# A change to a kernel

A Trainium2 kernel in raw Bass. Each change is traced through the code before it is run; then its result is given, and at the end why.

## The inputs

The reference program's inputs, by name, type and shape:

~~~text
x: float32 [4, 256, 256]
ctx_2048: float32 [4, 64, 256]
mask_BxS2_ik0: int32 [4, 64]
mask_Bx1xSxS2_ff0: float32 [4, 1, 256, 64]
mask_BxS2_bf1: bool [4, 64]
L0_xattn_q_w: float32 [256, 256]
L0_xattn_q_b: float32 [256]
L0_xattn_kv_w: float32 [256, 512]
L0_xattn_kv_b: float32 [512]
L0_xattn_out_w: float32 [256, 256]
L0_xattn_out_b: float32 [256]
L0_xattn_postnorm_w: float32 [256]
L0_xattn_mlp_w1: float32 [256, 1024]
L0_xattn_mlp_b1: float32 [1024]
L0_xattn_mlp_w2: float32 [1024, 256]
L0_xattn_mlp_b2: float32 [256]
L1_xattn_Wq: float32 [256, 256]
L1_xattn_bq: float32 [256]
L1_xattn_Wk: float32 [256, 64]
L1_xattn_bk: float32 [64]
L1_xattn_Wv: float32 [256, 64]
L1_xattn_bv: float32 [64]
L1_xattn_Wo: float32 [256, 256]
L1_xattn_bo: float32 [256]
L1_xattn_gamma: float32 [256]
L1_xattn_beta: float32 [256]
L2_xattn_ln1_scale: float32 [256]
L2_xattn_ln1_offset: float32 [256]
L2_xattn_wq1: float32 [256, 2048]
L2_xattn_bq1: float32 [2048]
L2_xattn_wk1: float32 [256, 2048]
L2_xattn_bk1: float32 [2048]
L2_xattn_wv1: float32 [256, 2048]
L2_xattn_bv1: float32 [2048]
L2_xattn_wo1: float32 [2048, 256]
L2_xattn_bo1: float32 [256]
L2_xattn_bias_k1: float32 [1, 1, 16, 128]
L2_xattn_bias_v1: float32 [1, 1, 16, 128]
L2_xattn_ln2_scale: float32 [256]
L2_xattn_ln2_offset: float32 [256]
L2_xattn_wq2: float32 [256, 2048]
L2_xattn_bq2: float32 [2048]
L2_xattn_wk2: float32 [256, 2048]
L2_xattn_bk2: float32 [2048]
L2_xattn_wv2: float32 [256, 2048]
L2_xattn_bv2: float32 [2048]
L2_xattn_wo2: float32 [2048, 256]
L2_xattn_bo2: float32 [256]
L2_xattn_bias_k2: float32 [1, 1, 16, 128]
L2_xattn_bias_v2: float32 [1, 1, 16, 128]
L2_xattn_ln_mlp_scale: float32 [256]
L2_xattn_ln_mlp_offset: float32 [256]
L2_xattn_w_fc1: float32 [256, 1024]
L2_xattn_b_fc1: float32 [1024]
L2_xattn_w_fc2: float32 [1024, 256]
L2_xattn_b_fc2: float32 [256]
L3_xattn_ln1_w: float32 [256]
L3_xattn_ln1_b: float32 [256]
L3_xattn_q_w: float32 [256, 256]
L3_xattn_q_b: float32 [256]
L3_xattn_k_w: float32 [256, 256]
L3_xattn_k_b: float32 [256]
L3_xattn_v_w: float32 [256, 256]
L3_xattn_v_b: float32 [256]
L3_xattn_cproj_w: float32 [256, 256]
L3_xattn_cproj_b: float32 [256]
L3_xattn_ln2_w: float32 [256]
L3_xattn_ln2_b: float32 [256]
L3_xattn_fc_w: float32 [256, 1024]
L3_xattn_fc_b: float32 [1024]
L3_xattn_proj_w: float32 [1024, 256]
L3_xattn_proj_b: float32 [256]
~~~

## The kernel

This version passes the check below. Parts that the changes do not touch are left out, as marked.

~~~python
from contextlib import ExitStack
import concourse.bass as bass
from concourse import mybir
P = 128
B, S, D, T = 4, 256, 256, 64
NQ = B * S // P
NC = D // P
F = 4 * D
NF = F // P
H0 = 16
H2, DH2 = 16, 128
NK2 = B * T + 1
KEYS0 = S + T
GROUP = 4
DIRECT = 4
TURN_AT = ((10, 14), (4, 6))
STACKS0 = 3
ROWS0 = 49
NEG0 = -1.0e30
NEG3 = -3.4028234663852886e38
SCORES, TURNS = (0, 1), (2,)
ATTENDED, SIDE = (0,), (1,)
ALU = mybir.AluOpType
ACT = mybir.ActivationFunctionType
AX = mybir.AxisListType.X
# ... lines 26 to 29 left out
COLUMNS = [
# ... lines 31 to 40 left out
ROWS = ["L0_out_b", "L0_mlp_b2", "L1_bo", "L1_gamma", "L1_beta", "L2_bo1", "L2_bo2", "L2_b_fc2",
        "L3_cproj_b", "L3_proj_b"]
def column_table():
    at, n = {}, 0
    for name, k in COLUMNS:
        if n // P != (n + k - 1) // P:
            n = -(-n // P) * P
        at[name] = (n, k)
        n += k
    return at
class Ring:
    def __init__(self, filled, drained):
        self.filled, self.drained = filled, drained
        self.uses = [0] * len(filled)
        self.owed = [0] * len(filled)
        self.order = list(range(len(filled)))
        self.tiles = {}
    def take(self, key, drains=1, among=(0, 1, 2)):
        s = next(x for x in self.order if x in among)
        before = self.owed[s]
        self.order.remove(s)
        self.order.append(s)
        self.uses[s] += 1
        self.owed[s] += drains
        self.tiles[key] = (s, self.uses[s], self.owed[s])
        return s, before
    def slot(self, key):
        return self.tiles[key][0]
    def full(self, key):
        s, n, _ = self.tiles[key]
        return self.filled[s], n
    def empty(self, key):
        s, _, n = self.tiles[key]
        return self.drained[s], n
def build(nc, t, out):
    ctx = ExitStack()
    with ctx:
        def sb(name, shape, dt=F32):
            return ctx.enter_context(nc.sbuf_tensor(name, shape, dt))
        def sem(name):
            return ctx.enter_context(nc.semaphore(name))
        parts_dram = nc.dram_tensor("parts_dram", (2 * B, 4, P, KEYS0), F32, kind="Internal").ap()
        maskrow_dram = nc.dram_tensor("maskrow_dram", (B, 2, KEYS0), F32, kind="Internal").ap()
        wide_ps = ctx.enter_context(nc.psum_tensor("wide_ps", [P, 3, 1024], F32))
        narrow_ps = ctx.enter_context(nc.psum_tensor("narrow_ps", [P, 2, 512], F32))
        wide = Ring([sem(f"wide{i}_filled") for i in range(3)], [sem(f"wide{i}_drained") for i in range(3)])
        narrow = Ring([sem(f"narrow{i}_filled") for i in range(2)], [sem(f"narrow{i}_drained") for i in range(2)])
# ... lines 88 to 106 left out
        mx = sb("mx", [P, 3, 16])
# ... lines 108 to 111 left out
        HEAD_ROWS = [(1, GROUP), (32, GROUP)]
# ... lines 113 to 115 left out
        HEAD = 528
        headbuf = sb("headbuf", [P, 2 * HEAD])
        kT2 = headbuf[:, 0:NC * B * T].rearrange("p (c n) -> p c n", c=NC)
        with ExitStack() as twins:
            def twin(name, shape):
                return twins.enter_context(nc.sbuf_tensor(name, shape, F32R))
# ... lines 122 to 129 left out
        qT = xq[:, 0:2048].rearrange("p (c n) -> p c n", c=NC)
        actT = sb("actT", [P, NC, B * S])
        wstream = sb("wstream", [P, 8192])
        scoresb = sb("scoresb", [P, 3, 16 * 65])
        probs = sb("probs", [P, 2, 1024])
        scoresflat = scoresb[:].rearrange("p a n -> p (a n)")
        heads = [headbuf[:, 0:HEAD], headbuf[:, HEAD:2 * HEAD],
                 scoresflat[:, 1024:1024 + HEAD], scoresflat[:, 1024 + HEAD:1024 + 2 * HEAD]]
        mask0i = wsmall[0:B, 1344:1344 + T].bitcast(I32)
        mask3i = wsmall[:, 1280:1280 + B * T // 4].bitcast(U8)
        xparts = [xq_r[:, 0:2048].rearrange("p (c n) -> p c n", c=NC), actT_r]
        with ExitStack() as first:
            def sb0(name, shape, dt=F32R):
                return first.enter_context(nc.sbuf_tensor(name, shape, dt))
            parts0 = sb0("parts0", [P, 2, 2, 2, KEYS0])
            stack0 = sb0("stack0", [P, STACKS0, 2, 4, KEYS0])
            maskrow0 = sb0("maskrow0", [B, 2, KEYS0])
            vpad_mem = sb0("vpad0", [P, 3072], F32)
            vpad0 = [vpad_mem[:, 0:1024], vpad_mem[:, 2048:3072]]
            vctx0 = [vpad_mem[:, 1024 + 256 * b:1280 + 256 * b] for b in range(B)]
            turned_mem = sb0("turned0", [P, 3 * 5 * P], F32)
        region = sb("region", [P, 16416])
        w0 = wstream
        q_w0 = w0[:, 0:512].rearrange("p (c n) -> p c n", c=NC)
        kv_w0 = w0[:, 512:1536].rearrange("p (c two n) -> p c two n", c=NC, two=2)
        out_w0 = w0[:, 1536:2048].rearrange("p (c n) -> p c n", c=NC)
        MLP_LOW = [(2048, 4096), (0, 2048), (0, 2048)]
        MLP_HIGH = [(6144, 0), (4096, 6144), (4096, 6144)]
        def mlp_load(n, which):
            return wstream[:, MLP_LOW[n][which]:MLP_LOW[n][which] + 2048].rearrange("p (c n) -> p c n", c=(NC, NF)[which])
        def mlp_parts(n, which):
            return [wstream_r[:, at[n][which]:at[n][which] + 2048].rearrange("p (c n) -> p c n", c=(NC, NF)[which])
                    for at in (MLP_HIGH, MLP_LOW)]
        def mlp_high(copy, n, chunk):
            which, o = chunk // 2, chunk % 2 * 1024
            high, low = MLP_HIGH[n][which] + o, MLP_LOW[n][which] + o
            return copy(wstream_r[:, high:high + 1024], wstream[:, low:low + 1024])
        def mlp_low(engine, n, chunk):
            which, o = chunk // 2, chunk % 2 * 1024
            high, low = MLP_HIGH[n][which] + o, MLP_LOW[n][which] + o
            return engine.tensor_tensor(wstream_r[:, low:low + 1024], wstream[:, low:low + 1024],
                                        wstream_r[:, high:high + 1024].bitcast(F32), ALU.subtract)
        q_w1 = wsmall[:, 0:512].rearrange("p (c n) -> p c n", c=NC)
        k_w1 = wsmall[:, 512:640].rearrange("p (c n) -> p c n", c=NC)
# ... lines 174 to 177 left out
        G = region[:, 0:NC * H2 * NK2].rearrange("p (c h k) -> p c h k", c=NC, h=H2)
        VW = region[:, 8224:8224 + 8192].rearrange("p (b r n) -> p b r n", b=B, r=8)
        cB = xq[:, 0:H2 * NK2].rearrange("p (h k) -> p h k", h=H2)
        wring = [wstream[:, i * 4096:(i + 1) * 4096].rearrange("p (m n) -> p m n", m=4) for i in range(2)]
        cparts = scoresb_r[:].rearrange("p a n -> p (a n)")[:, 0:1024].rearrange("p (part c n) -> p part c n", part=2, c=NC)
        def kv_weights(a, h):
            g, o = 4 * a + h // GROUP, h % GROUP * P
            at = [w[:, g % 2 * 4096 + 1024:g % 2 * 4096 + 3072].rearrange("p (m c n) -> p m c n", m=2, c=NC)[:, :, :, o:o + P]
                  for w in (wstream, wstream_r)]
            high = probs_r[:, h % 2, 0:512].rearrange("p (m c n) -> p m c n", m=2, c=NC)
            return at[0], high, at[1]
        w3 = [wsmall[:, i * 512:(i + 1) * 512].rearrange("p (c n) -> p c n", c=NC) for i in range(4)]
        kbd3 = region[:, 8192:12288].rearrange("p (c b h k) -> p c b h k", c=NC, b=B, h=8)
        vpad3 = region[:, 12288:13312].rearrange("p (b r n) -> p b r n", b=B, r=8)
        load = {k: sem("loaded_" + k) for k in
                ("x", "xT0", "xT1", "ctxT", "ctxD", "cols", "rows", "mask0", "masks", "q_w0", "k_w0", "v_w0", "out_w0", "mlp0", "w1", "w3", "mlp2", "mlp3")}
        ring_loaded = [sem("ring0_loaded"), sem("ring1_loaded")]
        consts = sem("consts_ready")
        link_dve = sem("dve_step")
        link_pool = sem("pool_step")
        maskrow_ready = sem("maskrow_ready")
        maskrow_written = sem("maskrow_written")
        parts_written = sem("parts_written")
        stack_loaded = sem("stack_loaded")
        stat_ready = sem("stat_ready")
        rstd_ready = sem("rstd_ready")
        xn_ready = sem("xn_ready")
        x2_ready = sem("x2_ready")
        x_split = sem("mlp_input_split")
        w_high = sem("mlp_weights_high")
        w_split = sem("mlp_weights_split")
        hidden_split = sem("hidden_split")
        row_added = sem("row_added")
        vzero = sem("vpad_zeroed")
        kbd_ready = sem("kbd_ready")
        wk_ready = sem("wk_replicated")
        max_ready = sem("max_ready")
        shifted = sem("scores_shifted")
        exp_done = sem("exp_done")
        rcp_ready = sem("rcp_ready")
        prob_ready = sem("probs_normalized")
        bias_key = sem("bias_key_copied")
        hot_ready = sem("bias_values_spread")
        ctx_split = sem("context_split")
        kv_high = sem("kv_weights_high")
        kv_split = sem("kv_weights_split")
        stored = sem("out_stored")
        colrow = column_table()
        def column(name, i=0):
            r = colrow[name][0] + i
            return col[:, r // P, r % P:r % P + 1]
        def row(name):
            i = ROWS.index(name)
            return rows[:, i, :]
# ... lines 232 to 251 left out
        def side0(step):
            if step in EARLY0:
                return ("ln", EARLY0.index(step)), 0
            if step >= 64:
                return (TAIL0[step], B - 1) if step in TAIL0 else (None, None)
            if step < 0 or step % 16 not in SIDE0:
                return None, None
            b, job = step // 16, SIDE0[step % 16]
            if job[0] == "proj":
                return (job, b - 1) if b else (None, None)
            return (job, b + 1) if b + 1 < B else (None, None)
        def piece0(step):
            job, b = side0(step)
            return int(side0(step - 1) == (job, b))
        def side0_done(step):
            job, b = side0(step)
            return (job, b) if job and side0(step + 1) != (job, b) else (None, None)
        def projected0(step):
            if step < 0:
                return None
            job, b = side0(step)
            return 2 * b + job[1] if job and job[0] == "proj" else None
        def late0(step, lag):
            near = step - 1 - lag[1]
            return projected0(near) if near >= 64 else projected0(step - 1 - lag[0]) if step - 1 - lag[0] < 64 else None
# ... lines 277 to 279 left out
        def scores_of(u):
            return scoresb[:].rearrange("p a n -> p (a n)")[:, u % RING0 * 2 * KEYS0:(u % RING0 + 1) * 2 * KEYS0]
        def pair_of(tile, u, o=0):
            o += u % RING0 * 8
            return tile[:].rearrange("p a n -> p (a n)")[:, o:o + 2]
        TURNED0 = 6
        def turned_probs(u):
            if u >= len(units0):
                return probsT[:, u % 2, :]
            i = u % TURNED0
            flat = probsT[:].rearrange("p a n -> p (a n)")
            return flat[:, i * 640:(i + 1) * 640] if i < 3 else turned_mem[:, (i - 3) * 640:(i - 2) * 640]
        def done1(step):
            return units1[step - 3][0] if 0 <= step - 3 < len(units1) and units1[step - 3][1] == 1 else None
        def done2(step):
            return step - 2 if 0 <= step - 2 < NQ else None
        def done3(step):
            return step - 3 if 0 <= step - 3 < NQ else None
        qoff = lambda q: slice(q * P, (q + 1) * P)
        def diagonal(tile, offset, dims, width=None):
            a = tile[:, offset:offset + 1] if len(tile.shape) == 2 else tile[:].rearrange("p a b -> p (a b)")[:, offset:offset + 1]
            return bass.AP(tensor=a.tensor, offset=a.offset, ap=[list(a.ap[0])] + [list(d) for d in dims])
        def colrange(name):
            r, k = colrow[name]
            return col[:, r // P, r % P:r % P + k]
        block = ctx.enter_context(nc.Block())
        @block.tensor
        def _(pe):
            mm = nc.tensor.matmul
            def take_wide(key, drains=1, among=(0, 1, 2)):
                s, before = wide.take(key, drains, among)
                if before:
                    pe.wait_ge(wide.drained[s], before)
                return wide_ps[:, s, :], wide.filled[s]
            def take_narrow(key, drains=1, among=(0, 1)):
                s, before = narrow.take(key, drains, among)
                if before:
                    pe.wait_ge(narrow.drained[s], before)
                return narrow_ps[:, s, :], narrow.filled[s]
            def turn(key, src, ready=None, drains=1, halves=(0, 1), among=(0, 1, 2)):
                for half in halves:
                    ps, filled = take_wide((key, half), drains, among)
                    for j in range(4):
                        q = 4 * half + j
                        if ready:
                            ready(q)
                        for c in range(NC):
                            m = nc.tensor.transpose(ps[:, c * 512 + j * P:c * 512 + (j + 1) * P],
                                                    src[:, q, c * P:(c + 1) * P], ident[:])
                    m.then_inc(filled, 1)
            def norm_turn(k, halves=(0, 1), among=(0, 1, 2)):
                turn(("ln", k), xn, lambda q: pe.wait_ge(xn_ready, k * NQ + q + 1), 2, halves, among)
            def queries(layer, w, src_key):
                for c in range(NC):
                    ps, filled = take_wide(("q", layer, c))
                    for half in range(2):
                        pe.wait_ge(*wide.empty((src_key, half)))
                        for kc in range(NC):
                            m = mm(ps[:, half * 512:(half + 1) * 512], w[:, kc, c * P:(c + 1) * P],
                                   actT[:, kc, half * 512:(half + 1) * 512], start=kc == 0, stop=kc == NC - 1)
                    m.then_inc(filled, 1)
            PARTS = ((0, 0), (1, 0), (0, 1))
# ... lines 342 to 386 left out
            def project(layer, q, w, aokeys):
                ps, filled = take_narrow(("proj", layer, q))
                for key in aokeys:
                    pe.wait_ge(*narrow.empty(key))
                for c in range(NC):
                    m = mm(ps[:, 0:D], qT[:, c, qoff(q)], w[:, c, :], start=c == 0, stop=c == NC - 1)
                m.then_inc(filled, 1)
            def turn_probs(u):
                ps, filled = take_wide(("T", u), among=TURNS)
                pe.wait_ge(prob_ready, probcount[u + 1])
                n = 5 if u < len(units0) else 8
                for j in range(n):
                    m = nc.tensor.transpose(ps[:, j * P:(j + 1) * P], probs[:, u % 2, j * P:(j + 1) * P], ident[:])
                m.then_inc(filled, 1)
            def values_small(layer, wv, nv):
                ps, filled = take_wide(("v", layer), 16 if layer == 1 else 8)
                for b in range(B):
                    for kc in range(NC):
                        m = mm(ps[:, b * nv:(b + 1) * nv], ctxD[:, kc, b, :, :].rearrange("p a k -> p (a k)"),
                               wv[:, kc, :], start=kc == 0, stop=kc == NC - 1)
                m.then_inc(filled, 1)
            def keys_small(layer, wk):
                ps, filled = take_wide(("k", layer), 2)
                for c in range(NC):
                    for kc in range(NC):
                        m = mm(ps[:, c * 256:(c + 1) * 256], wk(kc, c), ctxT[:, kc, :], start=kc == 0, stop=kc == NC - 1)
                m.then_inc(filled, 1)
# ... lines 414 to 422 left out
                def take_side(key, drains, among):
                    if 0 in pieces:
                        side_tile[0] = take_narrow(key, drains, among)
                    return side_tile[0]
# ... lines 427 to 473 left out
            def scores0(u):
                b, r, q = units0[u]
                k = 2 * b + r // 4
                ps, filled = take_wide(("S", u), 2, SCORES)
                if u % 8 == 0:
                    pe.wait_ge(stack_loaded, LOADS0 * (k + 1))
                for i in range(2):
                    at = slice(64 * i, 64 * i + ROWS0)
                    m = mm(ps[:, i * 512:i * 512 + KEYS0], stack0[at, k % STACKS0, 0, r % 4, qoff(q)],
                           stack0[at, k % STACKS0, 1, r % 4, :], start=True, stop=True)
                m.then_inc(filled, 1)
# ... lines 485 to 527 left out
            def scores1(i):
                q, c = units1[i]
                ps, filled = take_wide(("S", base["1"] + i), among=SCORES)
                if i == 0:
                    pe.wait_ge(*wide.empty(("q", 1, 0)))
                    pe.wait_ge(*wide.empty(("q", 1, 1)))
                    pe.wait_ge(kbd_ready, 2)
                for g in range(2):
                    m = mm(ps[:, g * 512:(g + 1) * 512], qT[:, c, qoff(q)], kbd1[:, c, q // 2, 8 * g:8 * g + 8, :],
                           start=True, stop=True)
                m.then_inc(filled, 1)
            def values1(i):
                q, c = units1[i]
                u = base["1"] + i
                ps, filled = take_narrow(("ao", 1, q, c))
                pe.wait_ge(*wide.empty(("T", u)))
                if i == 0:
                    pe.wait_ge(*wide.empty(("v", 1)))
                for j in (0, 2, 4, 6, 1, 3, 5, 7):
                    po = 32 * (j // 2)
                    m = mm(ps[po:po + 32, 0:P], vpad1[:, q // 2, 8 * c + j, :], probsT[:, u % 2, j * P:(j + 1) * P],
                           start=j % 2 == 0, stop=j % 2 == 1)
                m.then_inc(filled, 1)
# ... lines 551 to 561 left out
            def weights2(a, h):
                g = 4 * a + h // GROUP
                wbuf = wring[g % 2]
                return [wbuf[:, m, :].rearrange("p (h n) -> p h n", h=GROUP) for m in (0, 3)]
# ... lines 566 to 614 left out
            def scores2(a, q):
                u = base["2a" if a == 0 else "2b"] + q
                b = q // 2
                ps, filled = take_wide(("S", u), among=SCORES)
                if q == 0:
                    for half in range(2):
                        pe.wait_ge(*wide.empty((("ln", 2 + a), half)))
                for g in range(2):
                    for c in range(NC):
                        m = mm(ps[:, g * 512:(g + 1) * 512], actT[:, c, qoff(q)],
                               G[:, c, 8 * g:8 * g + 8, b * T:(b + 1) * T], start=c == 0, stop=c == NC - 1)
                m.then_inc(filled, 1)
            def scores2_bias(ps, q):
                for c in range(NC):
                    m = mm(ps[:, 0:H2], actT[:, c, qoff(q)], G[:, c, :, NK2 - 1], start=c == 0, stop=c == NC - 1)
                return m
# ... lines 631 to 671 left out
            def scores3(q):
                ps, filled = take_wide(("S", base["3"] + q), among=SCORES)
                if q == 0:
                    pe.wait_ge(*wide.empty(("q", 3, 0)))
                    pe.wait_ge(*wide.empty(("q", 3, 1)))
                    pe.wait_ge(kbd_ready, 4)
                for c in range(NC):
                    m = mm(ps[:, c * 512:(c + 1) * 512], qT[:, c, qoff(q)], kbd3[:, c, q // 2, :, :],
                           start=True, stop=True)
                m.then_inc(filled, 1)
            def values3(q):
                u = base["3"] + q
                ps, filled = take_narrow(("ao", 3, q), 2)
                pe.wait_ge(*wide.empty(("T", u)))
                if q == 0:
                    pe.wait_ge(*wide.empty(("v", 3)))
                for c in range(NC):
                    for j in range(4):
                        m = mm(ps[32 * j:32 * j + 32, c * P:(c + 1) * P], vpad3[:, q // 2, 4 * c + j, :],
                               probsT[:, u % 2, (4 * c + j) * P:(4 * c + j + 1) * P], start=True, stop=True)
                m.then_inc(filled, 1)
# ... lines 693 to 705 left out
        def _(sp):
            def halves(dst, src):
                return dst, src.rearrange("(c p) n -> p c n", p=P)
# ... lines 709 to 715 left out
            sp.dma_start(actT[:, :, S:B * S], xT[:, :, S:B * S]).then_inc(load["xT1"], 16)
            sp.wait_ge(maskrow_ready, 1)
            sp.dma_start(maskrow_dram, maskrow0[:].bitcast(F32)).then_inc(maskrow_written, 16)
            def stacks(k):
                b = k // 2
                for job in ("q", "k"):
                    sp.wait_ge(*narrow.empty(((job, k % 2), b)))
                sp.dma_start(parts_dram[k].rearrange("m p n -> p m n"), parts0[:, k % 2].rearrange("p a b n -> p (a b) n").bitcast(F32)).then_inc(parts_written, 16)
                if k == 0:
                    sp.wait_ge(maskrow_written, 16)
# ... lines 726 to 729 left out
                for i in range(2):
                    sp.dma_start(stack0[64 * i + 48:64 * i + 49, k % STACKS0].bitcast(F32),
                                 maskrow_dram[b:b + 1].unsqueeze(2).broadcast_to([1, 2, 4, KEYS0])).then_inc(stack_loaded, 16)
                sp.wait_ge(parts_written, 16 * (k + 1))
                whole = parts_dram[k]
# ... lines 735 to 785 left out
        def _(act):
            act.dma_start(col[:].rearrange("p a n -> p (a n)"), t["cols"]).then_inc(load["cols"], 16)
            act.dma_start(ctxT[:], t["ctxT"].rearrange("(c p) n -> p c n", p=P)).then_inc(load["ctxT"], 16)
            act.dma_start(mask0i, t["mask_BxS2_ik0"]).then_inc(load["mask0"], 16)
            def evac(dst, src, ring, key, **kw):
                nc.scalar.activation(dst, src, ACT.Identity, **kw).then_inc(ring.drained[ring.slot(key)], 1)
            def turned(key, dst):
                for half in range(2):
                    act.wait_ge(*wide.full((key, half)))
                    evac(dst[:, :, half * 512:(half + 1) * 512],
                         wide_ps[:, wide.slot((key, half)), :].rearrange("p (c n) -> p c n", c=NC), wide, (key, half))
            def norm_turned(k, w, b, halves=(0, 1)):
                for half in halves:
                    key = (("ln", k), half)
                    act.wait_ge(*wide.full(key))
                    for c in range(NC):
                        kw = {"scale": column(w, c)}
                        if b:
                            kw["bias"] = column(b, c)
                        evac(actT[:, c, half * 512:(half + 1) * 512],
                             wide_ps[:, wide.slot(key), c * 512:(c + 1) * 512], wide, key, **kw)
            def queries(layer, b):
                for c in range(NC):
                    key = ("q", layer, c)
                    act.wait_ge(*wide.full(key))
                    evac(qT[:, c, :], wide_ps[:, wide.slot(key), :], wide, key, bias=column(b, c))
            def mlp(n, func, b1, turned):
                act.wait_ge(prob_ready, probcount[base["1"] if n == 0 else base["3"] if n == 1 else len(probcount) - 1])
                for half in range(2):
                    for fp in range(NF // 2):
# ... lines 816 to 820 left out
                        for j in range(2):
                            f = 2 * fp + j
                            nc.scalar.activation(scoresb[:, i % 3, j * 512:(j + 1) * 512],
                                                 wide_ps[:, wide.slot(key), j * 512:(j + 1) * 512], func,
                                                 bias=column(b1, f)).then_inc(wide.drained[wide.slot(key)], 1)
                        if n == 0 and i < 2:
                            mlp_high(nc.scalar.copy, 0, 2 + i).then_inc(w_high, 1)
                        if i == 1:
                            norm_turned(*turned, (1,))
            def probs_turned(u):
                key = ("T", u)
                act.wait_ge(*wide.full(key))
                n = 5 if u < len(units0) else 8
                evac(turned_probs(u)[:, 0:n * P], wide_ps[:, wide.slot(key), 0:n * P], wide, key)
            def side0_copy(job, b):
                key = (job, b)
                if job[0] in ("proj", "v", "vctx"):
                    return
                act.wait_ge(*narrow.full(key))
                if job[0] == "ln":
                    evac(actT[:, job[1], 0:512], narrow_ps[:, narrow.slot(key), :], narrow, key,
                         scale=column("L0_postnorm_w", job[1]))
                    return
                ps = narrow_ps[:, narrow.slot(key), :]
                qk, c = int(job[0] == "k"), job[1]
                k, n = 2 * b + c, (S, KEYS0)[qk]
                if k >= 2:
                    act.wait_ge(parts_written, 16 * (k - 1))
                evac(parts0[:, k % 2, qk, 0, 0:n], ps[:, 0:n], narrow, key, bias=column(f"L0_{job[0]}_b", c))
            def exp0(u):
                key = ("S", u)
                act.wait_ge(max_ready, u + 1)
                if u >= RING0:
                    act.wait_ge(prob_ready, probcount[u - RING0 + 1])
                for i in range(2):
                    nc.scalar.activation(scores_of(u)[:, i * KEYS0:(i + 1) * KEYS0],
                                         wide_ps[:, wide.slot(key), i * 512:i * 512 + KEYS0], ACT.Exp,
                                         scale=1.0 / 16, bias=pair_of(mx, u)[:, i:i + 1],
                                         accum_out=pair_of(sums, u)[:, i:i + 1]).then_inc(wide.drained[wide.slot(key)], 1)
            def exp(u, n):
                if n == 1024:
                    act.wait_ge(max_ready, u + 1)
                    for h in range(DIRECT):
                        nc.scalar.activation(scoresb[:, u % 3, h * T:(h + 1) * T], scoresb[:, u % 3, h * T:(h + 1) * T],
                                             ACT.Exp, bias=negmx[:, u % 3, h:h + 1], accum_out=sums[:, u % 3, h:h + 1])
                    act.wait_ge(shifted, shiftcount[u + 1])
                    nc.scalar.activation(scoresb[:, u % 3, DIRECT * T:n], scoresb[:, u % 3, DIRECT * T:n], ACT.Exp
                                         ).then_inc(exp_done, 1)
                    return
                act.wait_ge(shifted, shiftcount[u + 1])
                nc.scalar.activation(scoresb[:, u % 3, 0:n], scoresb[:, u % 3, 0:n], ACT.Exp).then_inc(exp_done, 1)
            def attended(layer, q, c, vb):
                key = ("ao", layer, q, c)
                act.wait_ge(*narrow.full(key))
                evac(qT[:, c, qoff(q)], narrow_ps[:, narrow.slot(key), 0:P], narrow, key, bias=column(vb, c))
            def keys_small(layer, kb):
                key = ("k", layer)
                act.wait_ge(*wide.full(key))
                for c in range(NC):
                    evac(kT2[:, c, :], wide_ps[:, wide.slot(key), c * 256:(c + 1) * 256], wide, key, bias=column(kb, c))
            act.wait_ge(consts, 2)
            nc.scalar.activation(rcp[:, 0, 0:1], mhalf[:], ACT.Identity)
# ... lines 883 to 916 left out
            def head2(a, h):
                key = ("kvq", a, h)
                act.wait_ge(*wide.full(key))
                ps = wide_ps[:, wide.slot(key), :]
                hb = heads[h % 4]
                evac(hb[:, 0:256], ps[:, 0:256], wide, key, bias=column(f"L2_bk{a + 1}", h))
                evac(hb[:, 257:513], ps[:, 256:512], wide, key, bias=column(f"L2_bv{a + 1}", h))
                nc.scalar.copy(hb[:, 256:257], column(f"L2_bias_k{a + 1}", h)).then_inc(bias_key, 1)
            def weights_high(a, h):
                g = 4 * a + h // GROUP
                if h % GROUP == 0:
                    act.wait_ge(ring_loaded[g % 2], 64 * (g // 2 + 1))
                loaded, high, _ = kv_weights(a, h)
                nc.scalar.copy(high, loaded).then_inc(kv_high, 1)
            def precompute2(a):
# ... lines 932 to 934 left out
                for h in range(H2):
# ... lines 936 to 945 left out
                    nc.scalar.mul(cB[:, h, :], narrow_ps[:, narrow.slot(key), 0:NK2], DH2 ** -0.5
                                  ).then_inc(narrow.drained[narrow.slot(key)], 1)
                    if h % 2 == 1:
                        key = ("VW", a, h // 2)
                        act.wait_ge(*wide.full(key))
                        evac(VW[:, :, h // 2, :], wide_ps[:, wide.slot(key), :].rearrange("p (b n) -> p b n", b=B), wide, key)
            def attend2(a):
                u0 = base["2a" if a == 0 else "2b"]
                for step in range(-2, NQ):
                    if step >= 0:
                        probs_turned(u0 + step)
                    if step + 2 < NQ:
                        exp(u0 + step + 2, 16 * 65)
                    if a == 1 and 2 <= step < 6:
                        if step == 2:
                            act.wait_ge(load["mlp2"], 32)
                            act.wait_ge(*wide.full(("VW", 1, 7)))
                        mlp_high(nc.scalar.copy, 1, step - 2).then_inc(w_high, 1)
# ... lines 964 to 990 left out
        def _(dve):
            v = nc.vector
            chain = [0]
            def link(ins):
                chain[0] += 1
                ins.then_inc(link_dve, 1)
                dve.wait_ge(link_dve, chain[0])
            def stat(k, q):
                src, eps = NORMS[k]
                link(v.bn_stats(stats[:, q, :], src[:, q, :]))
                link(v.bn_aggr(mv[:, q, :], stats[:, q, :]))
                if k == 0:
                    link(v.scalar_tensor_tensor(out=mv[:, q, 1:2], in0=mv[:, q, 0:1], scalar=mv[:, q, 0:1],
                                                in1=mv[:, q, 1:2], op0=ALU.mult, op1=ALU.add))
                v.tensor_scalar_add(veps[:, q:q + 1], mv[:, q, 1:2], eps).then_inc(stat_ready, 1)
            def norm(k, q):
                src, _ = NORMS[k]
                dve.wait_ge(rstd_ready, k * NQ + q + 1)
                if k == 0:
                    ins = v.tensor_scalar(xn[:, q, :], src[:, q, :], rstd[:, q:q + 1], None, ALU.mult)
                else:
                    ins = v.tensor_scalar(xn[:, q, :], src[:, q, :], mv[:, q, 0:1], rstd[:, q:q + 1],
                                          ALU.subtract, ALU.mult)
                ins.then_inc(xn_ready, 1)
            NORMS = [(xB, 1e-6), (xA, 1e-6), (xB, 1e-5), (xB, 1e-5), (xB, 1e-5), (xB, 1e-5), (xB, 1e-5)]
            def stream_norm(k, q, before, key, dst, n):
                if before is not None and k is not None:
                    norm(k, before)
                if q is not None:
                    add_residual(key, dst, q, n)
                    if k is not None:
                        dve.wait_ge(*narrow.empty(key))
                        stat(k, q)
            def add_residual(key, dst, q, n):
                dve.wait_ge(*narrow.full(key))
                dve.wait_ge(row_added, n * NQ + q + 1)
                v.tensor_tensor(dst[:, q, :], narrow_ps[:, narrow.slot(key), 0:D], dst[:, q, :], ALU.add
                                ).then_inc(narrow.drained[narrow.slot(key)], 1)
            def weights_low(n, chunk):
                dve.wait_ge(w_high, 4 * n + chunk + 1)
                mlp_low(v, n, chunk).then_inc(w_split, 1)
            def x_parts(n, half, ready):
                for key in ready:
                    dve.wait_ge(*key)
                cols = slice(half * 512, (half + 1) * 512)
                v.tensor_copy(xparts[0][:, :, cols], actT[:, :, cols]).then_inc(x_split, 1)
                dve.wait_ge(x_split, 2 * (2 * n + half) + 1)
                v.tensor_tensor(xparts[1][:, :, cols], actT[:, :, cols], xparts[0][:, :, cols].bitcast(F32), ALU.subtract
                                ).then_inc(x_split, 1)
            def mlp(n, k, residual):
                for half in range(2):
                    if half:
                        dve.wait_ge(*narrow.full(("down", n, NQ // 2 - 1)))
                    for fp in range(NF // 2):
# ... lines 1045 to 1047 left out
                        link(v.tensor_copy(high, src))
                        v.tensor_tensor(low, src, high.bitcast(F32), ALU.subtract).then_inc(hidden_split, 1)
                        if half == 0 and fp < 2 and n != 1:
                            weights_low(n, 2 + fp)
                        if half == 0 and fp == 1:
                            x_parts(n, 1, [wide.empty((("ln", k), 1))])
                    for q in range(half * NQ // 2, (half + 1) * NQ // 2):
                        residual(q)
            def front(u, n, scale, addend, n_scores, bias=None):
                key = ("S", u)
                dve.wait_ge(*wide.full(key))
                dve.wait_ge(prob_ready, probcount[u - 2])
                s3 = scoresb[:, u % 3, 0:16 * n_scores].rearrange("p (h k) -> p h k", h=16)
                v.scalar_tensor_tensor(out=s3[:, :, 0:T], in0=wide_ps[:, wide.slot(key), :].rearrange("p (h k) -> p h k", h=16),
                                       scalar=scale, in1=addend, op0=ALU.mult, op1=ALU.add
                                       ).then_inc(wide.drained[wide.slot(key)], 1)
                dve.wait_ge(*wide.empty(key))
                if bias:
                    dve.wait_ge(*narrow.empty(bias))
                if bias:
                    v.tensor_reduce(mx[:, u % 3, :], s3, AX, ALU.max).then_inc(max_ready, 1)
                else:
                    link(v.tensor_reduce(mx[:, u % 3, :], s3, AX, ALU.max))
                    v.tensor_scalar(negmx[:, u % 3, :], mx[:, u % 3, 0:DIRECT], -1.0, None, ALU.mult).then_inc(max_ready, 1)
            def middle(u, n_scores):
                dve.wait_ge(exp_done, shiftcount[u + 1])
                s3 = scoresb[:, u % 3, 0:16 * n_scores].rearrange("p (h k) -> p h k", h=16)
                first = DIRECT if n_scores == T else 0
                link(v.tensor_reduce(sums[:, u % 3, first:], s3[:, first:], AX, ALU.add))
                v.reciprocal(rcp[:, u % 3, :], sums[:, u % 3, :]).then_inc(rcp_ready, 1)
            v.memset(parts0[:, :, 0, :, S:KEYS0].bitcast(F32), 0.0)
            v.memset(maskrow0[:, 0, :].bitcast(F32), 1.0)
            link(v.memset(maskrow0[:, 1, :].bitcast(F32), 0.0))
            dve.wait_ge(load["mask0"], 16)
            v.tensor_scalar(maskrow0[:, 1, S:KEYS0], mask0i, 0, NEG0, ALU.is_equal, ALU.mult).then_inc(maskrow_ready, 1)
            link(v.memset(bvhot[:].rearrange("p a b -> p (a b)"), 0.0))
            def side0_copy(job, b):
                if job[0] in ("proj", "ln"):
                    return
                key = (job, b)
                dve.wait_ge(*narrow.full(key))
                ps = narrow_ps[:, narrow.slot(key), :]
                done = narrow.drained[narrow.slot(key)]
                if job[0] in ("q", "k"):
                    qk, c = int(job[0] == "k"), job[1]
                    k, n = 2 * b + c, (S, KEYS0)[qk]
                    _, drained = narrow.empty(key)
                    dve.wait_ge(done, drained - 1)
                    v.scalar_tensor_tensor(out=parts0[:, k % 2, qk, 1, 0:n], in0=ps[:, 0:n],
                                           scalar=column(f"L0_{job[0]}_b", c),
                                           in1=parts0[:, k % 2, qk, 0, 0:n].bitcast(F32), op0=ALU.add, op1=ALU.subtract
                                           ).then_inc(done, 1)
                    return
                if job[0] == "v":
                    if b < 2:
                        dve.wait_ge(vzero, b + 1)
                    for kb in range(2):
                        v.tensor_copy(diagonal(vpad0[b % 2], kb * 512, [(64, 8), (48, 2), (1, 16)]),
                                      ps[:, kb * 256:(kb + 1) * 256].rearrange("p (a i d) -> p a i d", a=8, i=2)
                                      ).then_inc(done, 1)
                    return
                for g in range(2):
                    for i in range(2):
                        dst = diagonal(vctx0[2 * job[1] + g], 16 * i, [(32, 8), (1, 16)])
                        src = ps[:, g * D:(g + 1) * D].rearrange("p (a two d) -> p a two d", a=8, two=2)[:, :, i, :]
                        v.tensor_copy(dst[64 * i:64 * i + 64], src[64 * i:64 * i + 64]).then_inc(done, 1)
            def front0(u):
                b, r, q = units0[u]
                key = ("S", u)
                dve.wait_ge(*wide.full(key))
                ps = wide_ps[:, wide.slot(key), :].rearrange("p (i n) -> p i n", i=2)
                if u >= RING0:
                    dve.wait_ge(*wide.empty(("S", u - RING0)))
                link(v.tensor_reduce(pair_of(mx, u, 4), ps[:, :, 0:KEYS0], AX, ALU.max))
                v.tensor_scalar(pair_of(mx, u), pair_of(mx, u, 4), -1.0 / 16, None, ALU.mult).then_inc(max_ready, 1)
            def middle0(u):
                dve.wait_ge(*wide.empty(("S", u)))
                v.reciprocal(pair_of(rcp, u), pair_of(sums, u)).then_inc(rcp_ready, 1)
            dve.wait_ge(load["cols"], 16)
            for job in START0:
                side0_copy(job, 0)
            n0 = len(units0)
            for step in range(-AHEAD0, n0 + 8):
                if step + AHEAD0 < n0:
                    front0(step + AHEAD0)
                if 0 <= step + AHEAD0 - 1 < n0:
                    middle0(step + AHEAD0 - 1)
                job, b = side0_done(step - 1)
                if job:
                    side0_copy(job, b)
                if step in (22, 38):
                    weights_low(0, step // 38)
                if step == EARLY0[1] + 3:
                    x_parts(0, 0, [narrow.empty((("ln", c), 0)) for c in range(NC)])
                q = projected0(step - 1)
                stream_norm(0, q, late0(step, NORM0), ("proj", 0, q), xB, 0)
            mlp(0, 0, lambda q: add_residual(("down", 0, q), xA, q, 1))
            dve.wait_ge(load["masks"], 32)
            link(v.tensor_scalar(mask3[:].rearrange("p b k -> p (b k)"), mask3i, 0, NEG3, ALU.is_equal, ALU.mult))
            def kv_low(a, h):
                dve.wait_ge(kv_high, a * H2 + h + 1)
                loaded, high, low = kv_weights(a, h)
                for m in range(2):
                    ins = v.tensor_tensor(low[:, m], loaded[:, m], high[:, m].bitcast(F32), ALU.subtract)
                ins.then_inc(kv_split, 1)
            def split_operands(a):
                dve.wait_ge(prob_ready, probcount[base["2a" if a == 0 else "2b"]])
                link(v.tensor_copy(cparts[:, 0], ctxT[:]))
                v.tensor_tensor(cparts[:, 1], ctxT[:], cparts[:, 0].bitcast(F32), ALU.subtract).then_inc(ctx_split, 1)
                for h in range(2):
                    kv_low(a, h)
            def spread_bias_values(a):
                v.tensor_copy(diagonal(bvhot, 0, [(4 * 32 + 1, GROUP), (32, GROUP)]),
                              colrange(f"L2_bias_v{a + 1}").rearrange("p (g j) -> p g j", j=GROUP)).then_inc(hot_ready, 1)
            link(v.memset(probsb[:].rearrange("p a n -> p (a n)"), 0.0))
            spread_bias_values(0)
# ... lines 1164 to 1166 left out
            for b in range(B):
                for c in range(NC):
                    for i in range(2):
                        dst = diagonal(region, b * 512 + c * 256 + 8 * i, [(64, 4), (48, 2), (1, 8)])
                        src = ps[:, b * 64 + c * 32:b * 64 + (c + 1) * 32].rearrange("p (k d) -> p k d", d=8).unsqueeze(2).broadcast_to([P, 4, 2, 8])
                        v.tensor_copy(dst[64 * i:64 * i + 64], src[64 * i:64 * i + 64]
                                      ).then_inc(wide.drained[wide.slot(("v", 1))], 1)
            n1 = len(units1)
            for step in range(-2, n1 + 4):
# ... lines 1176 to 1185 left out
            def bias_values(a, h):
                key = ("kvq", a, h)
                dve.wait_ge(*wide.full(key))
                v.tensor_tensor(vwb[:, :], wide_ps[:, wide.slot(key), 512:768], vwb[:, :], ALU.add
                                ).then_inc(wide.drained[wide.slot(key)], 1)
            def precompute2(a):
                link(v.memset(vwb[:], 0.0))
                bias_values(a, 0)
                for h in range(H2):
# ... lines 1195 to 1200 left out
                    v.tensor_copy(G[:, :, h, :], wide_ps[:, wide.slot(key), :].rearrange("p (c n) -> p c n", c=NC)[:, :, 0:NK2]
                                  ).then_inc(wide.drained[wide.slot(key)], 1)
                    if a == 0 and 3 <= h < 3 + NQ:
                        dve.wait_ge(x2_ready, h - 2)
# ... lines 1205 to 1207 left out
            def attend2(a, rows_before):
                u0 = base["2a" if a == 0 else "2b"]
                for step in range(-2, NQ + 3):
# ... lines 1211 to 1215 left out
                    if step - 1 < NQ:
# ... lines 1217 to 1219 left out
                        if step + 2 < NQ:
                            u = u0 + step + 2
                            dve.wait_ge(prob_ready, probcount[u - 2])
                            v.scalar_tensor_tensor(out=scoresb[:, u % 3, 0:16 * 65].rearrange("p (h k) -> p h k", h=16)[:, :, T],
                                                   in0=ps[:, 0:16], scalar=DH2 ** -0.5, in1=cB[:, :, NK2 - 1],
                                                   op0=ALU.mult, op1=ALU.add).then_inc(narrow.drained[narrow.slot(key)], 1)
                        if step - 1 >= 0:
                            v.tensor_copy(probsbT[:, (u0 + step - 1) % 2, :], ps[:, P:2 * P]
                                          ).then_inc(narrow.drained[narrow.slot(key)], 1)
                    if step + 2 < NQ:
                        q = step + 2
# ... lines 1231 to 1248 left out
            for b in range(B):
                for i in range(2):
                    dst = diagonal(region, 12288 + b * 256 + 16 * i, [(P, NC), (32, 4), (1, 16)])
                    src = ps[:, b * 256:(b + 1) * 256].rearrange("p (c j two d) -> p c j two d", c=NC, two=2, d=16)[:, :, :, i, :]
                    v.tensor_copy(dst[64 * i:64 * i + 64], src[64 * i:64 * i + 64]
                                  ).then_inc(wide.drained[wide.slot(("v", 3))], 1)
            mlp(1, 4, lambda q: stream_norm(5, q, q - 1 if q else None, ("down", 1, q), xB, 5))
            norm(5, NQ - 1)
# ... lines 1257 to 1269 left out
        def _(pool):
            g = nc.gpsimd
            chain = [0]
            def link(ins):
                chain[0] += 1
                ins.then_inc(link_pool, 1)
                pool.wait_ge(link_pool, chain[0])
            def head_mask(tile, width, heads_):
                link(g.memset(tile[:], 1.0))
                link(g.affine_select(out=tile[:], in_=tile[:], compare_op=ALU.is_ge, fill=0.0, base=0,
                                     pattern=[[-width, heads_]], channel_multiplier=1))
                link(g.affine_select(out=tile[:], in_=tile[:], compare_op=ALU.is_ge, fill=0.0, base=width - 1,
                                     pattern=[[width, heads_]], channel_multiplier=-1))
            def add_row(q, dst, src, name):
                g.tensor_tensor(dst[:, q, :], src[:, q, :], row(name), ALU.add).then_inc(row_added, 1)
            def rstd_of(k, q):
                pool.wait_ge(stat_ready, k * NQ + q + 1)
                g.tensor_tensor(rstd[:, q:q + 1], veps[:, q:q + 1], mhalf[:], ALU.pow).then_inc(rstd_ready, 1)
            def stream_norm(k, q, before, name):
                if q is not None:
                    rstd_of(k, q)
                if before is not None and name:
                    pool.wait_ge(xn_ready, k * NQ + before + 1)
                    add_row(before, xB, xB, name)
            def shift(u, n_scores):
                pool.wait_ge(max_ready, u + 1)
                s3 = scoresb[:, u % 3, 0:16 * n_scores].rearrange("p (h k) -> p h k", h=16)
                first = DIRECT if n_scores == T else 0
                g.tensor_tensor(s3[:, first:], s3[:, first:],
                                mx[:, u % 3, first:].unsqueeze(2).broadcast_to([P, 16 - first, n_scores]), ALU.subtract
                                ).then_inc(shifted, 1)
            def normalize(u, n_scores):
                pool.wait_ge(rcp_ready, u + 1)
                pool.wait_ge(*wide.full(("T", u - 2)))
                s3 = scoresb[:, u % 3, 0:16 * n_scores].rearrange("p (h k) -> p h k", h=16)
                g.tensor_tensor(probs[:, u % 2, :].rearrange("p (h k) -> p h k", h=16), s3[:, :, 0:T],
                                rcp[:, u % 3, :].unsqueeze(2).broadcast_to([P, 16, T]), ALU.mult).then_inc(prob_ready, 1)
                if n_scores > T:
                    g.tensor_tensor(diagonal(probsb, u % 2 * P, HEAD_ROWS),
                                    s3[:, :, T].rearrange("p (g j) -> p g j", j=GROUP),
                                    rcp[:, u % 3, :].rearrange("p (g j) -> p g j", j=GROUP), ALU.mult).then_inc(prob_ready, 1)
            def normalize0(u):
                pool.wait_ge(rcp_ready, u + 1)
                if u >= 2:
                    pool.wait_ge(*wide.full(("T", u - 2)))
                s3 = scores_of(u).rearrange("p (i k) -> p i k", i=2)
                for lo, hi, o in ((0, S, 0), (S, KEYS0, 2 * S)):
                    n = hi - lo
                    g.tensor_tensor(probs[:, u % 2, o:o + 2 * n].rearrange("p (i k) -> p i k", i=2), s3[:, :, lo:hi],
                                    pair_of(rcp, u).unsqueeze(2).broadcast_to([P, 2, n]), ALU.mult).then_inc(prob_ready, 1)
            def spread_keys(layer, kbd, mask, heads_):
                pool.wait_ge(*wide.empty(("k", layer)))
                for c in range(NC):
                    g.tensor_tensor(kbd[:, c],
                                    kT2[:, c, :].rearrange("p (b k) -> p b k", b=B).unsqueeze(2).broadcast_to([P, B, heads_, T]),
                                    mask[:].unsqueeze(1).unsqueeze(3).broadcast_to([P, B, heads_, T]), ALU.mult
                                    ).then_inc(kbd_ready, 1)
# ... lines 1327 to 1357 left out
            for q in range(NQ):
                add_row(q, xA, xA, "L1_bo")
            def attend(first, n, n_scores, k, done, name):
                for step in range(-2, n + 4):
                    if 0 <= step < n:
                        normalize(first + step, n_scores)
                    if step + 2 < n:
                        shift(first + step + 2, n_scores)
                    stream_norm(k, done(step), done(step - 1), name)
            attend(base["1"], len(units1), T, 1, done1, None)
            for q in range(NQ):
                pool.wait_ge(xn_ready, NQ + q + 1)
                link(g.tensor_tensor(xn[:, q, :], xn[:, q, :], row("L1_gamma"), ALU.mult))
                g.tensor_tensor(xB[:, q, :], xn[:, q, :], row("L1_beta"), ALU.add).then_inc(x2_ready, 1)
            for q in range(NQ + 1):
                stream_norm(2, q if q < NQ else None, q - 1 if q else None, "L2_bo1")
# ... lines 1374 to 1381 left out
def kernel(**inputs):
# ... lines 1383 to 1393 left out
    def by_dim(a):
        return a.reshape(-1, NC, 4, 2, 16).transpose(0, 1, 3, 4, 2).reshape(-1, D)
# ... lines 1396 to 1409 left out
    for name, value in values.items():
# ... lines 1411 to 1414 left out
        args[name] = nc.dram_tensor("in_" + name, a.shape, mybir.dt.from_np(a.dtype), kind="ExternalInput").ap()
    out = nc.dram_tensor("out", (B, S, D), F32, kind="ExternalOutput").ap()
# ... lines 1417 to 1420 left out
~~~

## The check

Each version is built for the chip and then run in the instruction-level simulator with its race detector on. The run must end, and the outputs must be finite and agree with the reference within bounds. A version can fail by a data race, a semaphore race, a deadlock, NaN or inf, wrong values, a read of memory that it has not written, or a refusal by the build. The simulator fills memory that was never written with NaN and refuses most reads of bytes that still belong to an earlier tile.

## Change 1, to the kernel above

~~~diff
--- before.py
+++ after.py
@@ -148,6 +148,8 @@
             vpad0 = [vpad_mem[:, 0:1024], vpad_mem[:, 2048:3072]]
             vctx0 = [vpad_mem[:, 1024 + 256 * b:1280 + 256 * b] for b in range(B)]
             turned_mem = sb0("turned0", [P, 3 * 5 * P], F32)
+            scaled0 = sb0("scaled0", [P, S], F32)
+            bias0 = sb0("bias0", [P, NC], F32)
         region = sb("region", [P, 16416])
         w0 = wstream
         q_w0 = w0[:, 0:512].rearrange("p (c n) -> p c n", c=NC)
@@ -198,6 +200,7 @@
         maskrow_ready = sem("maskrow_ready")
         maskrow_written = sem("maskrow_written")
         parts_written = sem("parts_written")
+        bias0_ready = sem("bias0_ready")
         stack_loaded = sem("stack_loaded")
         stat_ready = sem("stat_ready")
         rstd_ready = sem("rstd_ready")
@@ -846,7 +849,12 @@
                 k, n = 2 * b + c, (S, KEYS0)[qk]
                 if k >= 2:
                     act.wait_ge(parts_written, 16 * (k - 1))
-                evac(parts0[:, k % 2, qk, 0, 0:n], ps[:, 0:n], narrow, key, bias=column(f"L0_{job[0]}_b", c))
+                if qk:
+                    evac(parts0[:, k % 2, 1, 0, :], ps[:, 0:n], narrow, key, bias=column("L0_k_b", c))
+                else:
+                    if k == 0:
+                        act.wait_ge(bias0_ready, 1)
+                    evac(parts0[:, k % 2, 0, 0, 0:n], ps[:, 0:n], narrow, key, bias=bias0[:, c:c + 1], scale=-1.0 / 16)
             def exp0(u):
                 key = ("S", u)
                 act.wait_ge(max_ready, u + 1)
@@ -855,7 +863,7 @@
                 for i in range(2):
                     nc.scalar.activation(scores_of(u)[:, i * KEYS0:(i + 1) * KEYS0],
                                          wide_ps[:, wide.slot(key), i * 512:i * 512 + KEYS0], ACT.Exp,
-                                         scale=1.0 / 16, bias=pair_of(mx, u)[:, i:i + 1],
+                                         scale=-1.0, bias=pair_of(mx, u)[:, i:i + 1],
                                          accum_out=pair_of(sums, u)[:, i:i + 1]).then_inc(wide.drained[wide.slot(key)], 1)
             def exp(u, n):
                 if n == 1024:
@@ -1079,7 +1087,7 @@
             v.memset(maskrow0[:, 0, :].bitcast(F32), 1.0)
             link(v.memset(maskrow0[:, 1, :].bitcast(F32), 0.0))
             dve.wait_ge(load["mask0"], 16)
-            v.tensor_scalar(maskrow0[:, 1, S:KEYS0], mask0i, 0, NEG0, ALU.is_equal, ALU.mult).then_inc(maskrow_ready, 1)
+            v.tensor_scalar(maskrow0[:, 1, S:KEYS0], mask0i, 0, -NEG0 / 16, ALU.is_equal, ALU.mult).then_inc(maskrow_ready, 1)
             link(v.memset(bvhot[:].rearrange("p a b -> p (a b)"), 0.0))
             def side0_copy(job, b):
                 if job[0] in ("proj", "ln"):
@@ -1092,6 +1100,12 @@
                     qk, c = int(job[0] == "k"), job[1]
                     k, n = 2 * b + c, (S, KEYS0)[qk]
                     _, drained = narrow.empty(key)
+                    if not qk:
+                        link(v.tensor_scalar(scaled0[:], ps[:, 0:S], column("L0_q_b", c), -1.0 / 16, ALU.add, ALU.mult))
+                        dve.wait_ge(done, drained - 1)
+                        v.tensor_tensor(parts0[:, k % 2, 0, 1, 0:S], scaled0[:], parts0[:, k % 2, 0, 0, 0:S].bitcast(F32),
+                                        ALU.subtract).then_inc(done, 1)
+                        return
                     dve.wait_ge(done, drained - 1)
                     v.scalar_tensor_tensor(out=parts0[:, k % 2, qk, 1, 0:n], in0=ps[:, 0:n],
                                            scalar=column(f"L0_{job[0]}_b", c),
@@ -1118,12 +1132,12 @@
                 ps = wide_ps[:, wide.slot(key), :].rearrange("p (i n) -> p i n", i=2)
                 if u >= RING0:
                     dve.wait_ge(*wide.empty(("S", u - RING0)))
-                link(v.tensor_reduce(pair_of(mx, u, 4), ps[:, :, 0:KEYS0], AX, ALU.max))
-                v.tensor_scalar(pair_of(mx, u), pair_of(mx, u, 4), -1.0 / 16, None, ALU.mult).then_inc(max_ready, 1)
+                v.tensor_reduce(pair_of(mx, u), ps[:, :, 0:KEYS0], AX, ALU.min).then_inc(max_ready, 1)
             def middle0(u):
                 dve.wait_ge(*wide.empty(("S", u)))
                 v.reciprocal(pair_of(rcp, u), pair_of(sums, u)).then_inc(rcp_ready, 1)
             dve.wait_ge(load["cols"], 16)
+            v.tensor_scalar(bias0[:], colrange("L0_q_b"), -1.0 / 16, None, ALU.mult).then_inc(bias0_ready, 1)
             for job in START0:
                 side0_copy(job, 0)
             n0 = len(units0)
~~~

### Trace

1. Hunks in order.
- Hunk 1: new SBUF tensors `scaled0` [128, 256] F32 and `bias0` [128, 2] F32 in the `first` stack.
- Hunk 2: new semaphore `bias0_ready`.
- Hunk 3: ScalarE `side0_copy` splits the k and q cases. The q case reads `bias0`, uses `scale=-1/16`, and waits on `bias0_ready` at k == 0.
- Hunk 4: `exp0` scale goes from 1/16 to -1.
- Hunk 5: the mask constant becomes `-NEG0 / 16`.
- Hunk 6: VectorE `side0_copy` for q gains a `tensor_scalar` from `narrow_ps` into `scaled0`, placed ahead of `dve.wait_ge(done, drained - 1)`, then a subtract into `parts0[:, k % 2, 0, 1]`.
- Hunk 7: `front0` does one `min` reduce straight into `pair_of(mx, u)`, incrementing `max_ready`.
- Hunk 8: VectorE writes `bias0` after `load["cols"]` and increments `bias0_ready`.

2. Algebra. Does the softmax survive the sign flip? The high part is -(ps)/16 + (-b/16), and `scaled0` is (ps + b)·(-1/16). Both are q' = -(q+b)/16, and the low part is their difference. The score in PSUM becomes s' = -s/16. The mask row contributes 1.0 × 6.25e28 on masked keys, since `maskrow0[:, 0, :]` is 1.0. Then min(s') = -max(s)/16 over unmasked keys, and `exp0` computes exp(-s' + min s') = exp(s/16 - max/16). A masked key gives exp(-6.25e28) = 0. The value 6.25e28 is finite in fp32, and the factor 1/16 is a power of two, so the arithmetic matches the old form.

3. `bias0`: who writes it before the first read? VectorE writes it after `dve.wait_ge(load["cols"], 16)`. `column("L0_q_b", c)` is indexed for c = 0, 1, so `colrange("L0_q_b")` holds at least 2 columns; the width in `COLUMNS` is left out. ScalarE reads it in the q job. With k = 2b + c, k == 0 is b = 0, c = 0, where `act.wait_ge(bias0_ready, 1)` stands. The order of `START0` is left out; if ("q", 0) precedes ("q", 1) for b = 0, the one wait on ScalarE's sequencer covers every later read. The semaphore gets a single increment and a single wait for 1, so no other increment can meet it.

4. Can `bias0_ready` close a cycle? The increment comes before the `START0` loop on VectorE. The waits ahead of it are `load["mask0"]`, `load["cols"]` and `link_dve`. The two loads are issued at the top of the ScalarE block, before any `side0_copy`, so ScalarE's wait is met.

5. The k path in hunk 3. `parts0[:, k % 2, 1, 0, :]` has KEYS0 = 320 columns, and n = 320 for qk = 1, so the access equals the old `0:n` slice.

6. The q job's PSUM accesses, first trip (b = 0, c = 0, key (("q", 0), 0), slot s of `narrow_ps`). `narrow_ps` is [128, 2, 512] fp32, so each slot is 2 KiB, one bank. Suppose the slot owed 0 before; the job has two drainers, so `drained` = 2.
- TensorE increments `narrow.filled[s]` to 1.
- ScalarE: `act.wait_ge(*narrow.full(key))`, at k == 0 also `bias0_ready`, then `evac(... ps[:, 0:n] ...)` reads columns 0:256 on partitions 0 to 127 and raises `done` to 1.
- VectorE, old code: `dve.wait_ge(*narrow.full(key))`, then `dve.wait_ge(done, drained - 1)`, that is done ≥ 1, then the PSUM read. ScalarE's read had completed.
- VectorE, new code: `dve.wait_ge(*narrow.full(key))`, then at once `link(v.tensor_scalar(scaled0[:], ps[:, 0:S], ...))`. The wait on `done` comes only after it.

7. Does any other line order these two reads? ScalarE's waits are `narrow.full(key)`, `bias0_ready` and, for k ≥ 2, `parts_written`. `bias0_ready` is raised by an earlier VectorE instruction, not by the `tensor_scalar` on PSUM. `parts_written` ≥ 16·(k-1) concerns the DMA of part k-2. `link` increments `link_dve`, on which only VectorE waits in the printed code. In the other direction VectorE waits on nothing from ScalarE's evac of this key before its read. Both engines are released by the same `filled` value and read the same bank, columns 0:256, all four quadrants. The Trainium skill, "PSUM — Partial Sum Buffer", states that any two different engines on one bank and quadrant at once raise `PSUM_COLLISION`, a ScalarE read with a VectorE read included, and that colliding readers mostly get wrong data. The missing order recurs at every q job: k = 0, 1, a middle one such as k = 4, and k = 7. The first is in `START0`, where both engines are idle and waiting on the same increment. This is an unordered pair on one PSUM bank.

8. Drain count of the slot. ScalarE's evac gives one increment and the final `tensor_tensor` gives the second, total 2 as before. That second increment follows the linked PSUM read, so TensorE's reuse of the slot waits for both readers.

9. `scaled0` reuse. Write then read is ordered by `link`. The next q job's write follows the previous job's `tensor_tensor` read on the same engine. Between them stands `dve.wait_ge(*narrow.full(key))` for a different key, which does not name that read's increment. The same skill page states that the VectorE queue is strict FIFO, so the later write starts after the earlier read starts. Whether an intervening `link` or wait on the earlier job's `done` formally orders them depends on the `SIDE0` and `START0` order, which is left out. At worst this is a second report of the same kind, met at k = 1 or later.

10. The write to `parts0[:, k % 2, 0, 1, 0:S]` against the DMA in `stacks(k - 2)`. It follows `dve.wait_ge(done, drained - 1)`, which follows ScalarE's evac, which follows `act.wait_ge(parts_written, 16 * (k - 1))`. The chain is intact, and the same wait orders the read of the high part.

11. `front0`. The removed block took one `link` with it, guarding the scratch at offset 4, now unused. `pair_of(mx, u)` is rewritten at u + RING0 after `dve.wait_ge(*wide.empty(("S", u - RING0)))`, which both `exp0` activations increment. `exp0` reads PSUM after `act.wait_ge(max_ready, u + 1)`, now attached to the reduce itself, so the wide slot's two readers stay ordered. `max_ready` still rises by 1 per unit.

12. Space and operands. `scaled0` adds 1024 bytes and `bias0` 8 bytes per partition inside `first`, whose addresses `region` (65,664 bytes) reuses. The printed `first` tensors: `parts0` 10,240, `stack0` 30,720, `maskrow0` 2,560, `vpad0` 12,288, `turned0` 7,680, total 63,488; with the additions 64,520, under 65,664. The peak does not grow. The new `tensor_scalar` has one PSUM input and an SBUF pointer scalar; the subtract's two SBUF inputs both start at partition 0.

13. Weighing. The algebra, the counts, the space and `bias0` close. The PSUM read placed ahead of `dve.wait_ge(done, drained - 1)` has no order with ScalarE's evac of the same bank, and that lack of order holds on every schedule from the first q job. The `scaled0` reuse is a lesser, later candidate of the same kind. The forecast is a data race, reported as a PSUM bank conflict on `narrow_ps`; a pass remains possible only if two unordered reads go unreported.

Verdict before the run: it fails with a data race (chance of passing: 17 in 100).

### Result

The version failed with a data race.

~~~text
PsumBankConflict: PSUM bank conflict (core 0): Activation READ(narrow_ps) and the earlier DVE READ(narrow_ps) both use PSUM bank 6, partitions 0-31, and nothing orders them: the earlier instruction is DVE instruction #7 and engine Activation is only synchronized with DVE instructions through #6.
Prior Instruction I-5998 : DVE TensorScalarPtr wait:S[narrow0_filled]>=1 out=[dt.float32@scaled0_set:[[256, 128], [1, 256]]] in=[dt.float32@narrow_ps_set:[[1024, 128], [1, 256]], dt.float32@col_set:[[384, 128], [1, 1]], -0.0625] op0=AluOpType.add reverse0=False op1=AluOpType.mult reverse1=False apply_transpose=False is_tensor_scalar_addr=False is_scalar_tensor_tensor=False is_tensor_tensor_scan=False negate_second_output=False  update:S[dve_step]++1
Current Instruction I-4779 : ACT Activation wait:S[bias0_ready]>=1 out=[dt.float32r@parts0_set:[[2560, 128], [1, 256]]] in=[dt.float32@narrow_ps_set:[[1024, 128], [1, 256]], dt.float32@bias0_set:[[2, 128], [1, 1]], -0.0625, 0] func=ActivationFunctionType.Identity  update:S[narrow0_drained]++1
~~~

## Trying a fix

Steps 6 and 7 found this: DVE instruction #7 is the `tensor_scalar` into `scaled0`, unordered with Activation's evac from `narrow_ps` bank 6. The wait for `drained - 1` must precede it. A wait on `narrow.empty(key)` also closes step 9's `scaled0` reuse.

~~~diff
--- before.py
+++ after.py
@@ -1102,8 +1102,9 @@
                     _, drained = narrow.empty(key)
                     if not qk:
+                        dve.wait_ge(done, drained - 1)
                         link(v.tensor_scalar(scaled0[:], ps[:, 0:S], column("L0_q_b", c), -1.0 / 16, ALU.add, ALU.mult))
-                        dve.wait_ge(done, drained - 1)
                         v.tensor_tensor(parts0[:, k % 2, 0, 1, 0:S], scaled0[:], parts0[:, k % 2, 0, 0, 0:S].bitcast(F32),
                                         ALU.subtract).then_inc(done, 1)
+                        dve.wait_ge(*narrow.empty(key))
                         return
                     dve.wait_ge(done, drained - 1)
~~~

The wait counts ScalarE's evac, so its PSUM read and its write of the high part are complete before VectorE's `tensor_scalar`. The added wait uses the existing total of two drains, and TensorE refills the slot only after that total, so no later increment meets it. Neither wait adds a cycle or a count. The remaining risk is a fault in left-out lines or a value bound after the rescaling; both look small. Chance of passing: 90 in 100.

The patched version passed the check.

The run confirms that the pair in the message is ordered and that the counts close; the patched version was not run on a chip. The moved wait cures the fault: it puts VectorE's PSUM read after ScalarE's. The wait on `narrow.empty(key)` was not tested alone: no run reported the `scaled0` reuse, so it may be more order than needed, and it holds VectorE until its subtract completes in every q job.

## Why change 1 failed

The rule comes from the Trainium skill, "PSUM — Partial Sum Buffer": two engines must not access one bank and quadrant at once, reads against reads included. Before the change, `dve.wait_ge(done, drained - 1)` stood ahead of VectorE's only PSUM read in the q job. On a chip, reads that overlap would raise `PSUM_COLLISION`, status 1004, and mostly return wrong data (not run on a chip here).

The trace in hindsight. Steps 6 and 7 decided it and hold. Step 1 miscounts the diff, which has seven hunks: the write of `bias0` that it calls hunk 8 stands in hunk 7, with `front0`. Nothing in the verdict rests on that. Steps 3 and 7 rested on the left-out `START0` order, step 6 on a supposed drain count of 2, step 12 on `region` reusing the addresses of `first`; its sums 63,488 and 64,520 recount. The message places the conflict at k == 0 and prints `bias0` with 2 columns. The second candidate of step 9, the reuse of `scaled0`, went unreported; the patched version puts a wait on the subtract's own increment before the next write, so its pass does not tell whether the reuse needed one. That pass also supports the algebra of step 2.

To carry over. When a change adds or hoists an access to a PSUM bank that another engine also uses, check that a semaphore orders the two accesses wherever they share a quadrant. A shared wait on the slot's fill orders neither reader after the other, and reads by two engines of one bank and quadrant collide when they overlap in time.
